# A change to a kernel

A Trainium2 kernel in raw Bass. Each change is traced through the code before it is run; then its result is given, and at the end why.

## The inputs

From the reference program:

~~~python
kernel_name = 'mk_prb_d1_jaxref_r4_b26716'
_drawn_inputs = setup_inputs
def setup_inputs(seed: int=0):
    np.random.seed(seed)
    _w = jnp.asarray
    def _L0_attn_setup():
        import jax, jax.numpy as jnp
        import numpy as np
        import math
        D_MODEL = 512
        NUM_HEADS = 16
        HEAD_DIM = D_MODEL // NUM_HEADS
        key = jax.random.key(seed)
        k_x, k_wqkv, k_bqkv, k_wo, k_bo = jax.random.split(key, 5)
        B, S = (2, 512)
        scale = 1.0 / math.sqrt(D_MODEL)
        return {'x': jax.random.normal(k_x, (B, S, D_MODEL), dtype=jnp.float32), 'w_qkv': jax.random.normal(k_wqkv, (3 * D_MODEL, D_MODEL), dtype=jnp.float32) * scale, 'b_qkv': jax.random.normal(k_bqkv, (3 * D_MODEL,), dtype=jnp.float32) * 0.01, 'w_out': jax.random.normal(k_wo, (D_MODEL, D_MODEL), dtype=jnp.float32) * scale, 'b_out': jax.random.normal(k_bo, (D_MODEL,), dtype=jnp.float32) * 0.01}
    _L0_attn_in = _L0_attn_setup()
    def _L0_ffn_setup():
        import jax, jax.numpy as jnp
        import numpy as np
        HIDDEN = 512
        INTER = 1408
        B, S = (2, 512)
        def _ternary(key, shape):
            return jax.random.randint(key, shape, -1, 2).astype(jnp.float32)
        key = jax.random.key(seed)
        ks = jax.random.split(key, 7)
        x = jax.random.normal(ks[0], (B, S, HIDDEN), dtype=jnp.float32)
        gate_w = _ternary(ks[1], (INTER, HIDDEN))
        up_w = _ternary(ks[2], (INTER, HIDDEN))
        down_w = _ternary(ks[3], (HIDDEN, INTER))
        gate_s = jax.random.uniform(ks[4], (INTER,), minval=0.01, maxval=0.1, dtype=jnp.float32)
        up_s = jax.random.uniform(ks[5], (INTER,), minval=0.01, maxval=0.1, dtype=jnp.float32)
        down_s = jax.random.uniform(ks[6], (HIDDEN,), minval=0.01, maxval=0.1, dtype=jnp.float32)
        return {'x': x, 'gate_w': gate_w, 'up_w': up_w, 'down_w': down_w, 'gate_s': gate_s, 'up_s': up_s, 'down_s': down_s}
    _L0_ffn_in = _L0_ffn_setup()
    _d = {'L0_attn_x': _L0_attn_in['x'], 'L0_attn_w_qkv': _L0_attn_in['w_qkv'], 'L0_attn_b_qkv': _L0_attn_in['b_qkv'], 'L0_attn_w_out': _L0_attn_in['w_out'], 'L0_attn_b_out': _L0_attn_in['b_out'], 'L0_ffn_gate_w': _L0_ffn_in['gate_w'], 'L0_ffn_up_w': _L0_ffn_in['up_w'], 'L0_ffn_down_w': _L0_ffn_in['down_w'], 'L0_ffn_gate_s': _L0_ffn_in['gate_s'], 'L0_ffn_up_s': _L0_ffn_in['up_s'], 'L0_ffn_down_s': _L0_ffn_in['down_s']}
    _x0 = _d['L0_attn_x']
    _d['L0_attn_x'] = jax.random.normal(jax.random.fold_in(jax.random.key(seed), 1), (16, 512, 512), dtype=_x0.dtype)
    del _x0
    return _d
def setup_inputs(seed=0):
    import zlib
    import numpy as np
    out = dict(_drawn_inputs(seed))
    spreads = {}
    factors = {'L0_attn_b_qkv': 8.0, 'L0_attn_b_out': 8.0}
    for name, (base, spread) in spreads.items():
        noise = np.random.default_rng([zlib.crc32(name.encode()), seed]).standard_normal(out[name].shape)
        drawn = base * np.exp(spread * noise) if base else spread * noise
        out[name] = jnp.asarray(drawn.astype(out[name].dtype))
    for name, factor in factors.items():
        out[name] = (out[name] * factor).astype(out[name].dtype)
    return out
~~~

## The kernel

This version passes the check below. Parts that the changes do not touch are left out, as marked.

~~~python
from contextlib import ExitStack
import math
import concourse.bass as bass
from concourse import mybir
F32 = mybir.dt.float32
F16 = mybir.dt.float16
I32 = mybir.dt.int32
ALU = mybir.AluOpType
ACT = mybir.ActivationFunctionType
AX = mybir.AxisListType.X
ABSMAX = bass.bass_isa.ReduceOp.absmax
P = 128
B, S, D = 16, 512, 512
H, HD = 16, 32
FF = 1408
EPS = 1e-5
DC = D // P
TT = S // P
NT = FF // P
QK = 2 * D // P
E3 = 3 * D
HG = P // HD
KQ = 3 * HD
MROWS = 2
KS_ROWS = KQ + MROWS
MSCALE = 1024.0
BIGHALF = 32768.0
OW = 66
HSHIFT = 2.0 ** -7
PW = 1280
POFF = [0, 512, 1024, 896]
AOFF = [(4, 0), (2, 256), (4, 128), (3, 0)]
PARTS = dict(v=3, q=3, k=3, g=2, u=2)
QK_BEFORE = {0: 1, 2: 2, 4: 3}
ITEMS = [("v", 2), ("v", 3)]
# ... lines 36 to 39 left out
STEPS = range(-1, H + 1)
PLACES = {-1: (3, 3, 2)} | {s: (2, 1, 1) for s in range(H - 1)}
def lay_out():
    parts = [(n, k) for n, (kind, _) in enumerate(ITEMS) for k in range(PARTS[kind])]
    placed, ends = {}, {}
    for step, counts in PLACES.items():
# ... lines 46 to 52 left out
PLACED, ENDS = lay_out()
def qk_count(kind, t):
    return 2 * t + (kind == "k") + 1
STACK_DMAS = 6
PER = dict(
# ... lines 58 to 70 left out
LN_SEMS = {"ln_stats", "ln_moments", "ln_vareps", "ln_norm", "ln_hi", "ln_lo", "ln_rstd", "x_loaded",
           "x_turned", "x_t_done"}
QKV, GATE, UP, OUT, DOWN = range(5)
WIDTHS = [E3, FF, FF, D, D]
CHUNKS = [DC, DC, DC, DC, NT]
WB = 512
BLOCKS = [c * w // WB for c, w in zip(CHUNKS, WIDTHS)]
FIRST_BLOCK = [sum(BLOCKS[:i]) for i in range(5)]
GROUP, LAG = 2, 4
GROUPS = [[(FIRST_BLOCK[i] + j, min(GROUP, BLOCKS[i] - j)) for j in range(0, BLOCKS[i], GROUP)]
          for i in range(5)]
MAX_COL = {QKV: 0, "hidden": 1, GATE: 2, UP: 3, OUT: 4, DOWN: 5, "bias": 6}
def groups_until(i):
    return sum(len(g) for g in GROUPS[:i + 1])
def at(b, name, n):
    return b * PER[name] + n
def block_program(nc, x, w_qkv_t, b_qkv, w_out_t, b_out, gate_t, up_t, down_t, gate_s, up_s, down_s, out):
    with ExitStack() as ctx:
        def sb(name, shape, dt=F32):
            return ctx.enter_context(nc.sbuf_tensor(name, shape, dt))
        x_t = sb("x_t", [P, DC, 2, S], F16)
        n_stack, n_v, n_p, n_h, n_o = H * S, TT * H * OW, 8 * PW, 2 * NT * S, 2 * TT * D
        n_weights = 2 * WB * sum(BLOCKS)
        memory = sb("memory", [P, n_weights + 2 * n_stack + n_v + n_p + n_h + n_o], F16)
        stage = sb("stage", [P, 2, 2, 2, S], F16)
# ... lines 96 to 99 left out
        ident = sb("ident", [P, P], F16)
        big_ident = sb("big_ident", [P, P], F16)
        future = sb("future", [P, P], F16)
        bqk = sb("bqk", [P, QK])
        gs = sb("gs", [P, NT])
        us = sb("us", [P, NT])
        tanh_scale = sb("tanh_scale", [P, NT])
        h_scale = sb("h_scale", [P, NT])
        amax = sb("amax", [P, 8])
        amax_all = sb("amax_all", [P, 8])
        two = sb("two", [P, 8])
        inv = sb("inv", [P, 8])
        cst = sb("cst", [P, 8])
        lo_block = sb("lo_block", [P, BLOCKS[GATE] + BLOCKS[UP]])
        lo_max = sb("lo_max", [P, 2])
        lo_flag = sb("lo_flag", [P, 2])
        stats = sb("stats", [P, TT, 6])
        moments = sb("moments", [P, TT, 2])
        vareps = sb("vareps", [P, TT])
# ... lines 119 to 125 left out
        ps = ctx.enter_context(nc.psum_tensor("ps", [P, 8, 512], F32))
# ... lines 127 to 133 left out
        def area(offset, n):
            return memory[:, offset:offset + n]
# ... lines 136 to 149 left out
        x_hl = area(o_p + 2 * TT * D, 2 * TT * D).rearrange("p (w t n) -> p w t n", w=2, t=TT)
        def h_t(w, f, toks=slice(0, S)):
            return h_all[:, NT - 1 - f, w, toks]
        def part_of(w, first_block, n):
            return area(2 * WB * first_block, 2 * WB * n).rearrange("p (j w n) -> p j w n", w=2, n=WB)[:, :, w, :]
        def float32_of(first_block, n):
            return area(2 * WB * (first_block + LAG), 2 * WB * n).bitcast(F32)
        def weight(i, w, chunk, cols):
            at_col = chunk * WIDTHS[i] + cols.start
            block, col = FIRST_BLOCK[i] + at_col // WB, at_col % WB
            n = cols.stop - cols.start
            assert col + n <= WB
            return memory[:, 2 * WB * block + WB * w + col:2 * WB * block + WB * w + col + n]
        sources = [w_qkv_t, gate_t, up_t, w_out_t, down_t]
        sem = {n: ctx.enter_context(nc.semaphore(n)) for n in PER}
        weights_loaded = [ctx.enter_context(nc.semaphore(f"weights_loaded{i}")) for i in range(5)]
        smalls_loaded = ctx.enter_context(nc.semaphore("smalls_loaded"))
        max_found = ctx.enter_context(nc.semaphore("max_found"))
        batch_ready = ctx.enter_context(nc.semaphore("batch_ready"))
        max_reduced = ctx.enter_context(nc.semaphore("max_reduced"))
        scaling = ctx.enter_context(nc.semaphore("scaling"))
        qkv_scaled = ctx.enter_context(nc.semaphore("qkv_scaled"))
        ffn_in_scaled = ctx.enter_context(nc.semaphore("ffn_in_scaled"))
        outs_scaled = ctx.enter_context(nc.semaphore("outs_scaled"))
        w_hi_done = ctx.enter_context(nc.semaphore("w_hi_done"))
        w_lo_done = ctx.enter_context(nc.semaphore("w_lo_done"))
        lo_found = ctx.enter_context(nc.semaphore("lo_found"))
        flags_done = ctx.enter_context(nc.semaphore("flags_done"))
        consts_done = ctx.enter_context(nc.semaphore("consts_done"))
        wait_over = {e: ctx.enter_context(nc.semaphore(f"wait_over_{e}")) for e in ("dve", "pool", "sp")}
        block = ctx.enter_context(nc.Block())
        N_CONSTS = 8
        N_QKV_SCALED = 7
        N_FFN_IN_SCALED = 4
        FFN_SPLIT_STEP = 0
        OUTS_STEP = 2
        POOL_A, POOL_B, POOL_C = 1, 4, 9
        OUTS_SPLIT = {4: (OUT, range(2)), 5: (DOWN, range(0, 2)), 6: (DOWN, range(2, 4)), 7: (DOWN, range(4, 6))}
        @block.sync
        def _(sp):
            sp.dma_start(x_in, x[0].rearrange("(t p) n -> p t n", p=P)).then_inc(sem["x_loaded"], 16)
            def load(i):
                sp.dma_start(float32_of(FIRST_BLOCK[i], BLOCKS[i]).rearrange("p (c n) -> p c n", c=CHUNKS[i]),
                             sources[i].rearrange("(c p) n -> p c n", p=P)).then_inc(weights_loaded[i], 16)
            load(QKV)
            for dst, src in [
                (bqk[:, :], b_qkv[0:2 * D].rearrange("(t p) -> p t", p=P)),
                (bv_bc[:, :], b_qkv[2 * D:E3].partition_broadcast(P)),
                (gs[:, :], gate_s.rearrange("(t p) -> p t", p=P)),
                (us[:, :], up_s.rearrange("(t p) -> p t", p=P)),
                (bout_bc[:, :], b_out.partition_broadcast(P)),
                (downs_bc[:, :], down_s.partition_broadcast(P)),
            ]:
                sp.dma_start(dst, src, allow_slow_non_contiguous=True).then_inc(smalls_loaded, 16)
            for i in (GATE, UP, OUT, DOWN):
                load(i)
            def row(b, last):
                for t in range(DC):
                    for j in range(HG):
                        name = f"stacked{j}"
                        if t:
                            sp.wait_ge(sem[name], at(b, name, 16 * STACK_DMAS * t)).then_inc(wait_over["sp"], 1)
                        for side, dst in enumerate([qs, ks]):
                            if j == 0:
                                sp.wait_ge(sem["qk_lo"], at(b, "qk_lo", 2 * t + side + 1))\
                                  .then_inc(wait_over["sp"], 1)
                            for g in range(3):
                                part = [(0, 0, 1), (0, 1, 0)][side][g]
                                sp.dma_start(dst[g * HD:(g + 1) * HD, t * HG + j, :],
                                             stage[j * HD:(j + 1) * HD, t % 2, side, part, :])\
                                  .then_inc(sem[name], 16)
                sp.wait_ge(sem["pv_ready"], at(b, "pv_ready", H))
                if not last:
                    sp.dma_start(x_in, x[b + 1].rearrange("(t p) n -> p t n", p=P)).then_inc(sem["x_loaded"], 16)
                for t in range(TT):
                    sp.dma_start(res[:, t, :], x[b].rearrange("(t p) n -> p t n", p=P)[:, t, :])\
                      .then_inc(sem["res_loaded"], 16)
                for t in range(TT):
                    sp.wait_ge(sem["out_added"], at(b, "out_added", t + 1))
                    sp.dma_start(out[b].rearrange("(t p) n -> p t n", p=P)[:, t, :], res[:, t, :])\
                      .then_inc(sem["out_stored"], 16)
            row(0, False)
            with sp.Fori(1, B - 1) as b:
                row(b, False)
            row(B - 1, True)
            sp.wait_ge(sem["out_stored"], B * PER["out_stored"])
        @block.tensor
        def _(pe):
            def mm(o, l, r, start, stop):
                return nc.tensor.matmul(o, lhsT=l, rhs=r, start=start, stop=stop, skip_group_check=True)
# ... lines 240 to 251 left out
            turn_x(0)
            pe.wait_ge(w_lo_done, groups_until(QKV))
            has_lo = {}
            def ffn_weights_ready():
                pe.wait_ge(w_lo_done, groups_until(UP))
                pe.wait_ge(flags_done, 1)
                has_lo["gate, up"] = pe.value_load(lo_flag[0:1, 0:1].bitcast(I32))
            def out_weights_ready():
                pe.wait_ge(w_lo_done, groups_until(DOWN))
                pe.wait_ge(flags_done, 2)
                has_lo["down"] = pe.value_load(lo_flag[0:1, 1:2].bitcast(I32))
            def row(b, first, last_row):
                def qk_part(bank, kind, t, k):
                    a, v = [(0, 0), (1, 0), (0, 1)][k]
                    col = (t + (DC if kind == "k" else 0)) * P
                    for c in range(DC):
                        last = mm(ps[:, bank, :], weight(QKV, a, c, slice(col, col + P)), x_t[:, c, v, :],
                                  k == 0 and c == 0, k == 2 and c == DC - 1)
                    if k == 2:
                        last.then_inc(sem["qk_ready"], 1)
                def v_part(bank, t, k):
                    a, v = [(0, 0), (1, 0), (0, 1)][k]
                    for c in range(DC):
                        last = mm(ps[:, bank, :], x_t[:, c, v, t * P:(t + 1) * P], weight(QKV, a, c, slice(2 * D, E3)),
                                  k == 0 and c == 0, k == 2 and c == DC - 1)
                    if k == 2:
                        last.then_inc(sem["v_ready"], 1)
# ... lines 279 to 347 left out
                def max_rows(s):
                    pe.wait_ge(sem["max_lo"], at(b, "max_lo", s + 1))
                    for qt in range(TT):
                        last = mm(ps[0:MROWS, 3, qt * P:(qt + 1) * P], max_hl[:, qt, :], ident[:, :], True, True)
                    last.then_inc(sem["max_rows_ready"], 1)
                def scores(s):
                    pe.wait_ge(sem["max_stored"], at(b, "max_stored", s + 1))
                    for kt in (0, 1, 3, 2):
                        w = S - kt * P
                        last = mm(ps_flat[:, POFF[kt]:POFF[kt] + w], ks[0:KS_ROWS, s, kt * P:(kt + 1) * P],
                                  qs[0:KS_ROWS, s, kt * P:S], True, True)
                    last.then_inc(sem["scores_ready"], 1)
                def values(s):
                    h = s
                    if s == 0:
                        pe.wait_ge(sem["v_lo"], at(b, "v_lo", TT))
                        pe.wait_ge(sem["ones_set"], at(b, "ones_set", 1))
                    else:
                        pe.wait_ge(sem["o_sum"], at(b, "o_sum", s))
# ... lines 367 to 442 left out
        def _(act):
            def split_hi(i, groups):
                for n in groups:
                    done = groups_until(i - 1) + n
                    if done >= 2:
                        act.wait_ge(w_lo_done, done - 1)
                    block, count = GROUPS[i][n]
                    nc.scalar.activation(part_of(0, block, count),
                                         float32_of(block, count).rearrange("p (j n) -> p j n", n=WB), ACT.Copy,
                                         scale=inv[:, MAX_COL[i]:MAX_COL[i] + 1]).then_inc(w_hi_done, 1)
            act.wait_ge(qkv_scaled, 1)
            split_hi(QKV, range(len(GROUPS[QKV])))
            def keep_x(b, first):
                if not first:
                    act.wait_ge(sem["up_ready"], at(b - 1, "up_ready", NT))
                for c in range(DC):
                    act.wait_ge(sem["x_turned"], at(b, "x_turned", c + 1))
                    nc.scalar.copy(x_t[:, c, :, :].rearrange("p w n -> p (w n)"),
                                   ps[:, 4 + c, :].bitcast(F16)).then_inc(sem["x_t_done"], 1)
            keep_x(0, True)
            act.wait_ge(qkv_scaled, N_QKV_SCALED)
            def row(b, first, last_row):
                def qk_hi(bank, kind, t):
                    n = qk_count(kind, t)
                    act.wait_ge(sem["qk_ready"], at(b, "qk_ready", n))
                    tile = t + (DC if kind == "k" else 0)
                    nc.scalar.activation(stage[:, t % 2, int(kind == "k"), 0, :], ps[:, bank, :], ACT.Identity,
                                         bias=bqk[:, tile:tile + 1]).then_inc(sem["qk_hi"], 1)
                def v_hi(t):
                    act.wait_ge(sem["v_biased"], at(b, "v_biased", t + 1))
                    if t == 0 and not (isinstance(b, int) and b == 0):
                        act.wait_ge(sem["out_stored"], at(b - 1, "out_stored", 16 * TT))
                    nc.scalar.copy(vv[:, t, :, 0:HD], hidden_tmp[:, t % 2, :].rearrange("p (h d) -> p h d", h=H))\
                        .then_inc(sem["v_hi"], 1)
                def tanh(bank, f):
                    act.wait_ge(sem["gate_ready"], at(b, "gate_ready", f + 1))
                    if f < 2:
                        act.wait_ge(sem["v_lo"], at(b, "v_lo", TT - 1 + f))
                    else:
                        act.wait_ge(sem["h_lo"], at(b, "h_lo", f - 1))
                    nc.scalar.activation(hidden_tmp[:, f % 2, :], ps[:, bank, :], ACT.Tanh,
                                         scale=tanh_scale[:, f:f + 1]).then_inc(sem["tanh_done"], 1)
                def h_hi(f):
                    act.wait_ge(sem["hidden"], at(b, "hidden", f + 1))
                    nc.scalar.copy(h_t(0, f), hidden_tmp[:, f % 2, :]).then_inc(sem["h_hi"], 1)
                def first_read(step, place):
                    for n in ENDS.get((step, place), []):
                        kind, i = ITEMS[n]
                        if kind in "qk":
                            qk_hi(6 + n % 2, kind, i)
                        elif kind == "g":
                            tanh(6 + n % 2, i)
                def second_read(step, place):
                    for n in ENDS.get((step, place), []):
                        kind, i = ITEMS[n]
                        if kind == "v":
                            v_hi(i)
                        elif kind == "u":
                            h_hi(i)
# ... lines 502 to 505 left out
                for step in STEPS:
                    nxt, val = step + 1, step - 1
                    first_read(step - 1, 2)
                    if 0 <= step < H:
                        act.wait_ge(sem["masked"], at(b, "masked", step + 1))
                        if step >= 2:
                            act.wait_ge(sem["pv_ready"], at(b, "pv_ready", step - 1))
                        nc.scalar.copy(ph[step % 2], p32[step % 2]).then_inc(sem["p_hi"], 1)
                    if 0 <= val:
                        act.wait_ge(sem["pv_ready"], at(b, "pv_ready", val + 1))
                        if val:
                            act.wait_ge(sem["o_sum"], at(b, "o_sum", val))
                        nc.scalar.copy(o_lo_sb[:, :, :], ps[:, 5, 0:TT * OW].rearrange(
                            "p (t w) -> p t w", t=TT)[:, :, HD + 2:OW]).then_inc(sem["o_lo_part"], 1)
                    if nxt < H:
                        act.wait_ge(sem["max_rows_ready"], at(b, "max_rows_ready", nxt + 1))
                        nc.scalar.copy(qs[KQ:KS_ROWS, nxt, :], ps[0:MROWS, 3, :]).then_inc(sem["max_stored"], 1)
                    first_read(step, 0)
                    second_read(step - 1, 2)
                    second_read(step, 0)
                    first_read(step, 1)
                    if nxt < H:
                        act.wait_ge(sem["scores_ready"], at(b, "scores_ready", nxt + 1))
                        if nxt >= 2:
                            act.wait_ge(sem["p_lo"], at(b, "p_lo", nxt - 1))
                        nc.scalar.activation(p32[nxt % 2], ps_flat[:, 0:PW], ACT.Exp,
                                             scale=cst[:, 0:1]).then_inc(sem["exp_done"], 1)
                    second_read(step, 1)
                    if first and step == FFN_SPLIT_STEP:
                        act.wait_ge(ffn_in_scaled, 3)
                        split_hi(GATE, range(len(GROUPS[GATE])))
                        split_hi(UP, range(len(GROUPS[UP])))
                        act.wait_ge(ffn_in_scaled, N_FFN_IN_SCALED)
                    if first and step in OUTS_SPLIT:
                        if step == min(OUTS_SPLIT):
                            act.wait_ge(outs_scaled, 3)
                        split_hi(*OUTS_SPLIT[step])
                for c in range(DC):
                    act.wait_ge(sem["attn_turned"], at(b, "attn_turned", c + 1))
                    if c == 0:
                        act.wait_ge(sem["scores_ready"], at(b, "scores_ready", H))
                    nc.scalar.copy(o_t[:, c, :, :].rearrange("p w n -> p (w n)"),
                                   ps[:, 4 + c, :].bitcast(F16)).then_inc(sem["attn_t_done"], 1)
                if not last_row:
                    keep_x(b + 1, False)
            row(0, True, False)
            with act.Fori(1, B - 1) as b:
                row(b, False, False)
            row(B - 1, False, True)
        @block.vector
        def _(dve):
            v = nc.vector
            def reduce_max(i):
                dve.wait_ge(weights_loaded[i], 16)
                v.tensor_reduce(amax[:, MAX_COL[i]:MAX_COL[i] + 1], float32_of(FIRST_BLOCK[i], BLOCKS[i]), AX,
                                ALU.max, apply_absolute_value=True)\
                    .then_inc(max_found if i == QKV else batch_ready, 1)
            def power_of_two(cols, count, done):
                v.tensor_scalar(amax_all[:, cols], amax_all[:, cols], 2.0 ** -60, None, ALU.max).then_inc(scaling, 1)
                dve.wait_ge(scaling, count + 1)
                v.tensor_scalar(two[:, cols].bitcast(I32), amax_all[:, cols].bitcast(I32), 0x7F800000, None,
                                ALU.bitwise_and).then_inc(scaling, 1)
                dve.wait_ge(scaling, count + 2)
                v.reciprocal(inv[:, cols], two[:, cols]).then_inc(done, 3)
                dve.wait_ge(done, 3)
            def split_lo(i, groups):
                for n in groups:
                    dve.wait_ge(w_hi_done, groups_until(i - 1) + n + 1)
                    block, count = GROUPS[i][n]
                    v.scalar_tensor_tensor(out=part_of(1, block, count),
                                           in0=float32_of(block, count).rearrange("p (j n) -> p j n", n=WB),
                                           scalar=inv[:, MAX_COL[i]:MAX_COL[i] + 1], in1=part_of(0, block, count),
                                           op0=ALU.mult, op1=ALU.subtract).then_inc(w_lo_done, 1)
            def find_lo(col, first_block, n, count):
                v.tensor_reduce(lo_block[:, 0:n], part_of(1, first_block, n).bitcast(I32), AX, ALU.max,
                                apply_absolute_value=True).then_inc(lo_found, 1)
                dve.wait_ge(lo_found, count + 1)
                v.tensor_reduce(lo_max[:, col:col + 1], lo_block[:, 0:n], AX, ALU.max,
                                apply_absolute_value=True).then_inc(lo_found, 1)
            def prepare_qkv():
                dve.wait_ge(smalls_loaded, 16 * 6)
                hid, bias = MAX_COL["hidden"], MAX_COL["bias"]
                v.tensor_tensor(h_scale[:, :], gs[:, :], us[:, :], ALU.mult).then_inc(max_found, 1)
                v.tensor_reduce(amax[:, bias:bias + 1], bqk[:, :], AX, ALU.max, apply_absolute_value=True)\
                    .then_inc(max_found, 1)
                v.tensor_reduce(amax[:, bias + 1:bias + 2], bv_bc[:, :], AX, ALU.max, apply_absolute_value=True)\
                    .then_inc(max_found, 1)
                dve.wait_ge(max_found, 1)
                v.tensor_reduce(amax[:, hid:hid + 1], h_scale[:, :], AX, ALU.max, apply_absolute_value=True)\
                    .then_inc(max_found, 1)
                reduce_max(QKV)
                dve.wait_ge(max_found, 5)
                v.tensor_tensor(amax[:, 0:1], amax[:, 0:1], amax[:, bias:bias + 1], ALU.max).then_inc(max_found, 1)
                dve.wait_ge(max_found, 6)
                v.tensor_tensor(amax[:, 0:1], amax[:, 0:1], amax[:, bias + 1:bias + 2], ALU.max)\
                    .then_inc(batch_ready, 1)
                dve.wait_ge(max_reduced, 1)
                power_of_two(slice(0, 2), 0, qkv_scaled)
                split_lo(QKV, range(len(GROUPS[QKV])))
                v.tensor_scalar(bqk[:, :], bqk[:, :], inv[:, 0:1], None, ALU.mult).then_inc(qkv_scaled, 1)
                v.tensor_scalar(bv_bc[:, :], bv_bc[:, :], inv[:, 0:1], None, ALU.mult).then_inc(qkv_scaled, 1)
                v.tensor_scalar(h_scale[:, :], h_scale[:, :], inv[:, hid:hid + 1], HSHIFT, ALU.mult, ALU.mult)\
                    .then_inc(qkv_scaled, 1)
                v.tensor_scalar(cst[:, 0:1], two[:, 0:1], two[:, 0:1], 1.0 / math.sqrt(HD), ALU.mult, ALU.mult)\
                    .then_inc(qkv_scaled, 1)
                dve.wait_ge(qkv_scaled, N_QKV_SCALED)
            def prepare_ffn_in():
                dve.wait_ge(max_reduced, 2)
                power_of_two(slice(2, 4), 2, ffn_in_scaled)
                v.tensor_scalar(tanh_scale[:, :], gs[:, :], two[:, 2:3], 0.5, ALU.mult, ALU.mult)\
                    .then_inc(ffn_in_scaled, 1)
                split_lo(GATE, range(len(GROUPS[GATE])))
                split_lo(UP, range(len(GROUPS[UP])))
                dve.wait_ge(w_lo_done, groups_until(UP))
                find_lo(0, FIRST_BLOCK[GATE], BLOCKS[GATE] + BLOCKS[UP], 0)
            def scale_outs():
                dve.wait_ge(max_reduced, 3)
                power_of_two(slice(4, 6), 4, outs_scaled)
                v.tensor_tensor(cst[:, 1:2], two[:, 0:1], two[:, 4:5], ALU.mult).then_inc(outs_scaled, 1)
                v.tensor_scalar(cst[:, 2:3], two[:, 1:2], two[:, 2:3], 0.5 / HSHIFT, ALU.mult, ALU.mult)\
                    .then_inc(outs_scaled, 1)
                dve.wait_ge(outs_scaled, 5)
                v.tensor_scalar(cst[:, 2:3], cst[:, 2:3], two[:, 3:4], two[:, 5:6], ALU.mult, ALU.mult)\
                    .then_inc(outs_scaled, 1)
                dve.wait_ge(outs_scaled, 6)
            def layernorm(b, first):
                dve.wait_ge(sem["x_loaded"], at(b, "x_loaded", 16))
                for t in range(TT):
                    v.bn_stats(stats[:, t, :], x_in[:, t, :]).then_inc(sem["ln_stats"], 1)
                for t in range(TT):
                    dve.wait_ge(sem["ln_stats"], at(b, "ln_stats", t + 1)).then_inc(wait_over["dve"], 1)
                    v.bn_aggr(moments[:, t, :], stats[:, t, :]).then_inc(sem["ln_moments"], 1)
                dve.wait_ge(sem["ln_moments"], at(b, "ln_moments", TT))
                v.tensor_scalar(vareps[:, :], moments[:, :, 1], EPS, None, ALU.add).then_inc(sem["ln_vareps"], 1)
            def normalise(b, t):
                dve.wait_ge(sem["ln_rstd"], at(b, "ln_rstd", 1))
                v.tensor_scalar(x_in[:, t, :], x_in[:, t, :], moments[:, t, 0:1], rstd[:, t:t + 1],
                                ALU.subtract, ALU.mult).then_inc(sem["ln_norm"], 1)
                dve.wait_ge(sem["ln_norm"], at(b, "ln_norm", t + 1))
                v.tensor_copy(x_hl[:, 0, t, :], x_in[:, t, :]).then_inc(sem["ln_hi"], 1)
                dve.wait_ge(sem["ln_hi"], at(b, "ln_hi", t + 1))
                v.tensor_tensor(x_hl[:, 1, t, :], x_in[:, t, :], x_hl[:, 0, t, :], ALU.subtract)\
                    .then_inc(sem["ln_lo"], 1)
            layernorm(0, True)
            for t in range(TT):
                normalise(0, t)
            prepare_qkv()
            def row(b, first, last_row):
                def qk_lo(bank, kind, t):
                    n = qk_count(kind, t)
                    dve.wait_ge(sem["qk_hi"], at(b, "qk_hi", n))
                    tile = t + (DC if kind == "k" else 0)
                    v.scalar_tensor_tensor(out=stage[:, t % 2, int(kind == "k"), 1, :], in0=ps[:, bank, :],
                                           scalar=bqk[:, tile:tile + 1],
                                           in1=stage[:, t % 2, int(kind == "k"), 0, :],
                                           op0=ALU.add, op1=ALU.subtract).then_inc(sem["qk_lo"], 1)
                def v_bias(bank, t):
                    dve.wait_ge(sem["v_ready"], at(b, "v_ready", t + 1))
                    if t >= 2:
                        dve.wait_ge(sem["v_lo"], at(b, "v_lo", t - 1))
                    v.tensor_tensor(hidden_tmp[:, t % 2, :], ps[:, bank, :], bv_bc[:, :], ALU.add)\
                        .then_inc(sem["v_biased"], 1)
                def v_lo(t):
                    dve.wait_ge(sem["v_hi"], at(b, "v_hi", t + 1))
                    v.tensor_tensor(vv[:, t, :, HD + 2:OW],
                                    hidden_tmp[:, t % 2, :].rearrange("p (h d) -> p h d", h=H),
                                    vv[:, t, :, 0:HD], ALU.subtract).then_inc(sem["v_lo"], 1)
                def gated(bank, f):
                    dve.wait_ge(sem["tanh_done"], at(b, "tanh_done", f + 1))
                    v.scalar_tensor_tensor(out=hidden_tmp[:, f % 2, :], in0=hidden_tmp[:, f % 2, :], scalar=1.0,
                                           in1=ps[:, bank, :], op0=ALU.add, op1=ALU.mult).then_inc(sem["gated"], 1)
                def hidden(bank, f):
                    dve.wait_ge(sem["gated"], at(b, "gated", f + 1))
                    dve.wait_ge(sem["up_ready"], at(b, "up_ready", f + 1))
                    v.scalar_tensor_tensor(out=hidden_tmp[:, f % 2, :], in0=hidden_tmp[:, f % 2, :],
                                           scalar=h_scale[:, f:f + 1], in1=ps[:, bank, :], op0=ALU.mult,
                                           op1=ALU.mult).then_inc(sem["hidden"], 1)
                def h_lo(f):
                    dve.wait_ge(sem["h_hi"], at(b, "h_hi", f + 1))
                    v.tensor_tensor(h_t(1, f), hidden_tmp[:, f % 2, :], h_t(0, f), ALU.subtract)\
                        .then_inc(sem["h_lo"], 1)
                def first_read(step, place):
                    for n in ENDS.get((step, place), []):
                        kind, i = ITEMS[n]
                        bank = 6 + n % 2
                        if kind == "v":
                            v_bias(bank, i)
                        elif kind in "qk":
                            qk_lo(bank, kind, i)
                        elif kind == "g":
                            gated(bank, i)
                        else:
                            hidden(bank, i)
                def second_read(step, place):
                    for n in ENDS.get((step, place), []):
                        kind, i = ITEMS[n]
                        if kind == "v":
                            v_lo(i)
                        elif kind == "u":
                            h_lo(i)
                def row_max(s):
                    for n, qts in enumerate([(3,), (0, 2), (1,)]):
                        dve.wait_ge(sem["max_scores_ready"], at(b, "max_scores_ready", 3 * s + n + 1))
                        for qt in qts:
                            bank, col = AOFF[qt]
                            v.tensor_reduce(minus_max[:, qt:qt + 1], ps[:, bank, col:col + (qt + 1) * P], AX,
                                            ALU.max, negate=True).then_inc(sem["block_max"], 1)
                    dve.wait_ge(sem["block_max"], at(b, "block_max", 4 * s + 4))
                    v.tensor_scalar(max_hl[:, :, 0], minus_max[:, :], 1.0 / MSCALE, None, ALU.mult)\
                        .then_inc(sem["max_hi"], 1)
                    dve.wait_ge(sem["max_hi"], at(b, "max_hi", s + 1))
                    v.scalar_tensor_tensor(out=max_hl[:, :, 1], in0=minus_max[:, :], scalar=1.0 / MSCALE,
                                           in1=max_hl[:, :, 0], op0=ALU.mult, op1=ALU.subtract)\
                        .then_inc(sem["max_lo"], 1)
                def attention_out(h):
                    o_ps = ps[:, 5, 0:TT * OW].rearrange("p (t w) -> p t w", t=TT)
                    cols = slice(h * HD, (h + 1) * HD)
                    dve.wait_ge(sem["o_lo_part"], at(b, "o_lo_part", h + 1))
                    v.reciprocal(l_recip[:, :], o_ps[:, :, HD]).then_inc(sem["o_recip"], 1)
# ... lines 725 to 728 left out
                                    l_recip[:, :].unsqueeze(2).to_broadcast([P, TT, HD]), ALU.mult)\
                        .then_inc(sem["o_norm"], 1)
                    dve.wait_ge(sem["o_norm"], at(b, "o_norm", h + 1))
                    v.tensor_copy(o_hl[:, 0, :, cols], o_tmp[:, :, :]).then_inc(sem["o_hi"], 1)
                    dve.wait_ge(sem["o_hi"], at(b, "o_hi", h + 1))
                    v.tensor_tensor(o_hl[:, 1, :, cols], o_tmp[:, :, :], o_hl[:, 0, :, cols], ALU.subtract)\
                        .then_inc(sem["o_lo"], 1)
                    dve.wait_ge(sem["o_lo"], at(b, "o_lo", h + 1))
                qk_lo(0, "q", 0)
                qk_lo(1, "k", 0)
                if first:
                    reduce_max(GATE)
                for t in range(2):
                    v_bias(4 + t, t)
                for t in range(2):
                    v_lo(t)
                for step in STEPS[:-2]:
                    nxt, val = step + 1, step - 1
                    row_max(nxt)
                    first_read(step - 1, 2)
                    second_read(step - 1, 1)
                    if 0 <= val:
                        attention_out(val)
                    first_read(step, 0)
                    second_read(step - 1, 2)
                    first_read(step, 1)
                    second_read(step, 0)
                    if first and step == -1:
                        reduce_max(UP)
                    if first and step == FFN_SPLIT_STEP:
                        prepare_ffn_in()
                    if first and step == OUTS_STEP:
                        reduce_max(OUT)
                    if first and step == OUTS_STEP + 1:
                        reduce_max(DOWN)
                    if first and step in OUTS_SPLIT:
                        if step == min(OUTS_SPLIT):
                            scale_outs()
                        split_lo(*OUTS_SPLIT[step])
                        if step == max(OUTS_SPLIT):
                            dve.wait_ge(w_lo_done, groups_until(DOWN))
                            find_lo(1, FIRST_BLOCK[DOWN], BLOCKS[DOWN], 2)
                first_read(H - 2, 2)
                second_read(H - 2, 1)
                second_read(H - 2, 2)
                attention_out(H - 2)
                def combine(t):
                    dve.wait_ge(sem["proj_ready"], at(b, "proj_ready", t + 1))
                    v.scalar_tensor_tensor(out=ffn_out[:, t, :], in0=ps[:, t, :], scalar=cst[:, 1:2],
                                           in1=ffn_out[:, t, :], op0=ALU.mult, op1=ALU.add)\
                        .then_inc(sem["both_added"], 1)
                    dve.wait_ge(sem["both_added"], at(b, "both_added", t + 1))
                    dve.wait_ge(sem["x_plus_bias"], at(b, "x_plus_bias", t + 1))
                    v.tensor_tensor(res[:, t, :], res[:, t, :], ffn_out[:, t, :], ALU.add)\
                        .then_inc(sem["out_added"], 1)
                for t in range(TT):
                    if t == 3 and not last_row:
                        for i in range(TT):
                            normalise(b + 1, i)
# ... lines 788 to 793 left out
                    if t == 0:
                        attention_out(H - 1)
                    if t == 2 and not last_row:
                        layernorm(b + 1, False)
                for t in range(TT):
                    if t == 0:
                        dve.wait_ge(sem["ffn_scaled"], at(b, "ffn_scaled", TT))
                    combine(t)
            row(0, True, False)
            with dve.Fori(1, B - 1) as b:
                row(b, False, False)
            row(B - 1, False, True)
        @block.gpsimd
        def _(pool):
# ... lines 808 to 811 left out
            g.memset(minus_half[:, :], -0.5).then_inc(consts_done, 1)
            pool.wait_ge(consts_done, 4)
            g.affine_select(out=ident[:, :], in_=ident[:, :], compare_op=ALU.not_equal, fill=1.0, base=0,
                            pattern=[[-1, P]], channel_multiplier=1).then_inc(consts_done, 1)
            g.affine_select(out=big_ident[:, :], in_=big_ident[:, :], compare_op=ALU.not_equal, fill=BIGHALF,
                            base=0, pattern=[[-1, P]], channel_multiplier=1).then_inc(consts_done, 1)
            g.affine_select(out=future[:, :], in_=future[:, :], compare_op=ALU.is_ge, fill=-BIGHALF,
                            base=0, pattern=[[-1, P]], channel_multiplier=1).then_inc(consts_done, 1)
            def all_max(cols, count):
                pool.wait_ge(batch_ready, count)
                g.partition_all_reduce(amax_all[:, cols], amax[:, cols], P, ABSMAX).then_inc(max_reduced, 1)
                pool.wait_ge(max_reduced, [1, 3, 5].index(count) + 1)
            def all_lo(col, count):
                pool.wait_ge(lo_found, count)
                g.partition_all_reduce(lo_flag[:, col:col + 1], lo_max[:, col:col + 1], P, ABSMAX)\
                    .then_inc(flags_done, 1)
                pool.wait_ge(flags_done, col + 1)
            def rstd_of(b):
                pool.wait_ge(sem["ln_vareps"], at(b, "ln_vareps", 1))
                g.tensor_tensor(rstd[:, :], vareps[:, :], minus_half[:, :], ALU.pow).then_inc(sem["ln_rstd"], 1)
            rstd_of(0)
            pool.wait_ge(consts_done, N_CONSTS - 1)
            pool.wait_ge(sem["ln_rstd"], 1)
            g.memset(ks[KQ:KS_ROWS, :, :], MSCALE).then_inc(consts_done, 1)
            pool.wait_ge(consts_done, N_CONSTS)
            all_max(slice(0, 2), 1)
            def row(b, first, last_row):
                if not (isinstance(b, int) and b == 0):
                    pool.wait_ge(sem["out_stored"], at(b - 1, "out_stored", 16 * TT))
                edge = vv[:, :, :, HD:HD + 2].rearrange("p k h w -> p (k h) w")
                pool.wait_ge(sem["x_t_done"], at(b, "x_t_done", DC)).then_inc(wait_over["pool"], 1)
                g.memset(edge[:, :, 1:2], 0.0)
                g.memset(edge[:, :, 0:1], 1.0).then_inc(sem["ones_set"], 1)
                def p_lo(s):
                    pool.wait_ge(sem["p_hi"], at(b, "p_hi", s + 1))
                    if s >= 2:
                        pool.wait_ge(sem["pv_ready"], at(b, "pv_ready", s - 1))
                    g.tensor_tensor(pl[s % 2], p32[s % 2], ph[s % 2], ALU.subtract).then_inc(sem["p_lo"], 1)
                for s in range(H + 1):
                    if first and s in (POOL_A, POOL_B, POOL_C):
                        pool.wait_ge(sem["masked"], s)
                    if first and s == POOL_A:
                        all_max(slice(2, 4), 3)
                        all_lo(0, 2)
                    if first and s == POOL_B:
                        all_max(slice(4, 6), 5)
                    if first and s == POOL_C:
                        all_lo(1, 4)
                    if s >= 1:
                        p_lo(s - 1)
                    if s < H:
                        pool.wait_ge(sem["exp_done"], at(b, "exp_done", s + 1)).then_inc(wait_over["pool"], 1)
                        blocks = p32_blocks[s % 2]
                        g.affine_select(out=blocks, in_=blocks, compare_op=ALU.is_ge, fill=0.0, base=0,
                                        pattern=[[0, 3], [1, P]], channel_multiplier=-1)
                        part = p32[s % 2][:, POFF[3]:POFF[3] + P]
                        g.affine_select(out=part, in_=part, compare_op=ALU.is_ge, fill=0.0, base=0,
                                        pattern=[[1, P]], channel_multiplier=-1).then_inc(sem["masked"], 1)
                if not last_row:
                    rstd_of(b + 1)
                for t in range(TT):
                    pool.wait_ge(sem["res_loaded"], at(b, "res_loaded", 16 * TT))
                    g.tensor_tensor(res[:, t, :], res[:, t, :], bout_bc[:, :], ALU.add)\
                        .then_inc(sem["x_plus_bias"], 1)
            row(0, True, False)
            with pool.Fori(1, B - 1) as b:
                row(b, False, False)
            row(B - 1, False, True)
def kernel(L0_attn_x, L0_attn_w_qkv, L0_attn_b_qkv, L0_attn_w_out, L0_attn_b_out, L0_ffn_gate_w, L0_ffn_up_w,
           L0_ffn_down_w, L0_ffn_gate_s, L0_ffn_up_s, L0_ffn_down_s):
# ... lines 882 to 893 left out
    args = {k: nc.dram_tensor(k, a.shape, F32, kind="ExternalInput").ap() for k, a in arrays.items()}
    out = nc.dram_tensor("out", (B, S, D), F32, kind="ExternalOutput").ap()
# ... lines 896 to 899 left out
~~~

## The check

Each version is built for the chip and then run in the instruction-level simulator with its race detector on. The run must end, and the outputs must be finite and agree with the reference within bounds. A version can fail by a data race, a semaphore race, a deadlock, NaN or inf, wrong values, a read of memory that it has not written, or a refusal by the build. The simulator fills memory that was never written with NaN and refuses most reads of bytes that still belong to an earlier tile.

## Change 1, to the kernel above

~~~diff
--- before.py
+++ after.py
@@ -106,6 +106,7 @@
         tanh_scale = sb("tanh_scale", [P, NT])
         h_scale = sb("h_scale", [P, NT])
         amax = sb("amax", [P, 8])
+        part_max = sb("part_max", [P, 4])
         amax_all = sb("amax_all", [P, 8])
         two = sb("two", [P, 8])
         inv = sb("inv", [P, 8])
@@ -164,6 +165,7 @@
         sem = {n: ctx.enter_context(nc.semaphore(n)) for n in PER}
         weights_loaded = [ctx.enter_context(nc.semaphore(f"weights_loaded{i}")) for i in range(5)]
         smalls_loaded = ctx.enter_context(nc.semaphore("smalls_loaded"))
+        part_max_found = [ctx.enter_context(nc.semaphore(f"part_max_found{i}")) for i in range(5)]
         max_found = ctx.enter_context(nc.semaphore("max_found"))
         batch_ready = ctx.enter_context(nc.semaphore("batch_ready"))
         max_reduced = ctx.enter_context(nc.semaphore("max_reduced"))
@@ -181,9 +183,12 @@
         N_CONSTS = 8
         N_QKV_SCALED = 7
         N_FFN_IN_SCALED = 4
-        FFN_SPLIT_STEP = 0
-        OUTS_STEP = 2
-        POOL_A, POOL_B, POOL_C = 1, 4, 9
+        SPLIT_AT_START = {-1: (GATE, range(0, 4)), 0: (UP, range(0, 3))}
+        SPLIT_AT_END = {-1: (GATE, range(4, 6)), 0: (UP, range(3, 6)), 5: (OUT, range(0, 1)), 6: (OUT, range(1, 2))}
+        SPLIT_AT_END |= {s: (DOWN, range(s - 7, s - 6)) for s in range(7, 11)} | {11: (DOWN, range(4, 6))}
+        FFN_FLAG_STEP = 1
+        OUT_MAX_STEP = 2
+        DOWN_MAX_STEPS = [3, 4, 5]
         OUTS_SPLIT = {4: (OUT, range(2)), 5: (DOWN, range(0, 2)), 6: (DOWN, range(2, 4)), 7: (DOWN, range(4, 6))}
         @block.sync
         def _(sp):
@@ -517,6 +522,9 @@
                             act.wait_ge(sem["o_sum"], at(b, "o_sum", val))
                         nc.scalar.copy(o_lo_sb[:, :, :], ps[:, 5, 0:TT * OW].rearrange(
                             "p (t w) -> p t w", t=TT)[:, :, HD + 2:OW]).then_inc(sem["o_lo_part"], 1)
+                    if first and step in SPLIT_AT_START:
+                        act.wait_ge(ffn_in_scaled, N_FFN_IN_SCALED)
+                        split_hi(*SPLIT_AT_START[step])
                     if nxt < H:
                         act.wait_ge(sem["max_rows_ready"], at(b, "max_rows_ready", nxt + 1))
                         nc.scalar.copy(qs[KQ:KS_ROWS, nxt, :], ps[0:MROWS, 3, :]).then_inc(sem["max_stored"], 1)
@@ -531,15 +539,10 @@
                         nc.scalar.activation(p32[nxt % 2], ps_flat[:, 0:PW], ACT.Exp,
                                              scale=cst[:, 0:1]).then_inc(sem["exp_done"], 1)
                     second_read(step, 1)
-                    if first and step == FFN_SPLIT_STEP:
-                        act.wait_ge(ffn_in_scaled, 3)
-                        split_hi(GATE, range(len(GROUPS[GATE])))
-                        split_hi(UP, range(len(GROUPS[UP])))
-                        act.wait_ge(ffn_in_scaled, N_FFN_IN_SCALED)
-                    if first and step in OUTS_SPLIT:
-                        if step == min(OUTS_SPLIT):
+                    if first and step in SPLIT_AT_END:
+                        if SPLIT_AT_END[step][0] == OUT:
                             act.wait_ge(outs_scaled, 3)
-                        split_hi(*OUTS_SPLIT[step])
+                        split_hi(*SPLIT_AT_END[step])
                 for c in range(DC):
                     act.wait_ge(sem["attn_turned"], at(b, "attn_turned", c + 1))
                     if c == 0:
@@ -555,11 +558,17 @@
         @block.vector
         def _(dve):
             v = nc.vector
-            def reduce_max(i):
+            def reduce_max(i, part, parts):
+                first, end = BLOCKS[i] * part // parts, BLOCKS[i] * (part + 1) // parts
+                col = MAX_COL[i]
                 dve.wait_ge(weights_loaded[i], 16)
-                v.tensor_reduce(amax[:, MAX_COL[i]:MAX_COL[i] + 1], float32_of(FIRST_BLOCK[i], BLOCKS[i]), AX,
-                                ALU.max, apply_absolute_value=True)\
-                    .then_inc(max_found if i == QKV else batch_ready, 1)
+                v.tensor_reduce(part_max[:, part:part + 1], float32_of(FIRST_BLOCK[i] + first, end - first), AX,
+                                ALU.max, apply_absolute_value=True).then_inc(part_max_found[i], 1)
+                if part == parts - 1:
+                    dve.wait_ge(part_max_found[i], parts)
+                    v.tensor_reduce(amax[:, col:col + 1], part_max[:, 0:parts], AX, ALU.max)\
+                        .then_inc(max_found if i == QKV else batch_ready, 1)
+                    dve.wait_ge(max_found if i == QKV else batch_ready, [5, 2, 3, 4, 5][i])
             def power_of_two(cols, count, done):
                 v.tensor_scalar(amax_all[:, cols], amax_all[:, cols], 2.0 ** -60, None, ALU.max).then_inc(scaling, 1)
                 dve.wait_ge(scaling, count + 1)
@@ -593,8 +602,7 @@
                 dve.wait_ge(max_found, 1)
                 v.tensor_reduce(amax[:, hid:hid + 1], h_scale[:, :], AX, ALU.max, apply_absolute_value=True)\
                     .then_inc(max_found, 1)
-                reduce_max(QKV)
-                dve.wait_ge(max_found, 5)
+                reduce_max(QKV, 0, 1)
                 v.tensor_tensor(amax[:, 0:1], amax[:, 0:1], amax[:, bias:bias + 1], ALU.max).then_inc(max_found, 1)
                 dve.wait_ge(max_found, 6)
                 v.tensor_tensor(amax[:, 0:1], amax[:, 0:1], amax[:, bias + 1:bias + 2], ALU.max)\
@@ -609,15 +617,12 @@
                 v.tensor_scalar(cst[:, 0:1], two[:, 0:1], two[:, 0:1], 1.0 / math.sqrt(HD), ALU.mult, ALU.mult)\
                     .then_inc(qkv_scaled, 1)
                 dve.wait_ge(qkv_scaled, N_QKV_SCALED)
-            def prepare_ffn_in():
+                reduce_max(GATE, 0, 1)
+            def scale_ffn_in():
                 dve.wait_ge(max_reduced, 2)
                 power_of_two(slice(2, 4), 2, ffn_in_scaled)
                 v.tensor_scalar(tanh_scale[:, :], gs[:, :], two[:, 2:3], 0.5, ALU.mult, ALU.mult)\
                     .then_inc(ffn_in_scaled, 1)
-                split_lo(GATE, range(len(GROUPS[GATE])))
-                split_lo(UP, range(len(GROUPS[UP])))
-                dve.wait_ge(w_lo_done, groups_until(UP))
-                find_lo(0, FIRST_BLOCK[GATE], BLOCKS[GATE] + BLOCKS[UP], 0)
             def scale_outs():
                 dve.wait_ge(max_reduced, 3)
                 power_of_two(slice(4, 6), 4, outs_scaled)
@@ -735,16 +740,27 @@
                         .then_inc(sem["o_lo"], 1)
                     dve.wait_ge(sem["o_lo"], at(b, "o_lo", h + 1))
                 qk_lo(0, "q", 0)
+                if first:
+                    reduce_max(UP, 0, 3)
                 qk_lo(1, "k", 0)
                 if first:
-                    reduce_max(GATE)
+                    reduce_max(UP, 1, 3)
                 for t in range(2):
                     v_bias(4 + t, t)
                 for t in range(2):
                     v_lo(t)
+                if first:
+                    reduce_max(UP, 2, 3)
                 for step in STEPS[:-2]:
                     nxt, val = step + 1, step - 1
                     row_max(nxt)
+                    if first and step in SPLIT_AT_START:
+                        if step == -1:
+                            scale_ffn_in()
+                        split_lo(*SPLIT_AT_START[step])
+                    if first and step == FFN_FLAG_STEP:
+                        dve.wait_ge(w_lo_done, groups_until(UP))
+                        find_lo(0, FIRST_BLOCK[GATE], BLOCKS[GATE] + BLOCKS[UP], 0)
                     first_read(step - 1, 2)
                     second_read(step - 1, 1)
                     if 0 <= val:
@@ -753,21 +769,17 @@
                     second_read(step - 1, 2)
                     first_read(step, 1)
                     second_read(step, 0)
-                    if first and step == -1:
-                        reduce_max(UP)
-                    if first and step == FFN_SPLIT_STEP:
-                        prepare_ffn_in()
-                    if first and step == OUTS_STEP:
-                        reduce_max(OUT)
-                    if first and step == OUTS_STEP + 1:
-                        reduce_max(DOWN)
-                    if first and step in OUTS_SPLIT:
-                        if step == min(OUTS_SPLIT):
-                            scale_outs()
-                        split_lo(*OUTS_SPLIT[step])
-                        if step == max(OUTS_SPLIT):
-                            dve.wait_ge(w_lo_done, groups_until(DOWN))
-                            find_lo(1, FIRST_BLOCK[DOWN], BLOCKS[DOWN], 2)
+                    if first and step == OUT_MAX_STEP:
+                        reduce_max(OUT, 0, 1)
+                    if first and step in DOWN_MAX_STEPS:
+                        reduce_max(DOWN, DOWN_MAX_STEPS.index(step), len(DOWN_MAX_STEPS))
+                    if first and step == DOWN_MAX_STEPS[-1]:
+                        scale_outs()
+                    if first and step in SPLIT_AT_END:
+                        split_lo(*SPLIT_AT_END[step])
+                    if first and step == max(SPLIT_AT_END):
+                        dve.wait_ge(w_lo_done, groups_until(DOWN))
+                        find_lo(1, FIRST_BLOCK[DOWN], BLOCKS[DOWN], 2)
                 first_read(H - 2, 2)
                 second_read(H - 2, 1)
                 second_read(H - 2, 2)
@@ -848,14 +860,16 @@
                         pool.wait_ge(sem["pv_ready"], at(b, "pv_ready", s - 1))
                     g.tensor_tensor(pl[s % 2], p32[s % 2], ph[s % 2], ALU.subtract).then_inc(sem["p_lo"], 1)
                 for s in range(H + 1):
-                    if first and s in (POOL_A, POOL_B, POOL_C):
+                    if first and s == 0:
+                        pool.wait_ge(sem["ones_set"], 1)
+                        all_max(slice(2, 4), 3)
+                    if first and s in (FFN_FLAG_STEP + 1, DOWN_MAX_STEPS[-1] + 1, max(SPLIT_AT_END) + 2):
                         pool.wait_ge(sem["masked"], s)
-                    if first and s == POOL_A:
-                        all_max(slice(2, 4), 3)
+                    if first and s == FFN_FLAG_STEP + 1:
                         all_lo(0, 2)
-                    if first and s == POOL_B:
+                    if first and s == DOWN_MAX_STEPS[-1] + 1:
                         all_max(slice(4, 6), 5)
-                    if first and s == POOL_C:
+                    if first and s == max(SPLIT_AT_END) + 2:
                         all_lo(1, 4)
                     if s >= 1:
                         p_lo(s - 1)
~~~

### Trace

1. Hunks in order.
 - `part_max` [P,4] F32 is new (16 bytes per partition).
 - Five semaphores `part_max_found` are new.
 - `SPLIT_AT_START`, `SPLIT_AT_END`, `FFN_FLAG_STEP`, `OUT_MAX_STEP` and `DOWN_MAX_STEPS` replace `FFN_SPLIT_STEP`, `OUTS_STEP` and `POOL_*`; `OUTS_SPLIT` stays.
 - ACT: `split_hi` is spread over steps -1, 0 and 5 to 11.
 - DVE: `reduce_max` works by parts. GATE moves into `prepare_qkv`, UP moves before the step loop, OUT stays at step 2, and DOWN moves to steps 3 to 5. `find_lo(0)` moves to step 1 and `find_lo(1)` to the end of step 11.
 - Pool: `all_max` runs at s=0 and s=6, `all_lo` at s=2 and s=13.

2. Geometry. BLOCKS = 12, 11, 11, 4, 11; FIRST_BLOCK = 0, 12, 23, 34, 38; `groups_until` = 6, 12, 18, 20, 26. One block is 1024 fp16, one slot. The float32 form of block j sits in slot j+4.

3. Do the split ranges cover every group once, in order? GATE 0..3 and 4..5 at step -1; UP 0..2 and 3..5 at step 0; OUT 0 at step 5 and 1 at step 6; DOWN 0, 1, 2, 3 at steps 7 to 10 and 4, 5 at step 11. `range(s - 7, s - 6)` gives 0 at s=7 and 3 at s=10. The counts reach 12, 18, 20 and 26, and both engines use the same dictionaries.

4. Can a split overwrite float32 data still needed? UP group 0 (done=12) writes slots 23, 24, which held blocks 19, 20 of GATE groups 3 and 4 (global 9 and 10). `act.wait_ge(w_lo_done, done - 1)` waits for 11, so global groups 0..10 are over. Group 13 writes 25, 26 (blocks 21, 22, global groups 10 and 11) and waits for 12. DOWN group 0 (global 20) writes 38, 39, held by OUT blocks 34, 35 (global 18), and waits for 19. The lag holds. The maxima: GATE and UP are reduced before any GATE split; OUT's slots 38..41 are read at step 2, before global group 20; DOWN's slots 42..52 are read by step 5, and the first DOWN split is at step 7.

5. DOWN's float32 reaches slots 49..52, beyond the weights' 49 slots. Does the later split meet the area's next user? The layout lines are left out; `h_t` indexing `NT - 1 - f` suggests `h_all` follows, with f=7 in slot 52 and f=10 in slot 49. Parts: v 6, q/k 18, g/u 44, total 68 = 8 + 15·4. If every q/k item precedes f=7, u7 is part index 55, which is step 11 place 2. Its `hidden` is `first_read(11, 2)` on DVE in step 12. The last `split_lo` is at the end of step 11, followed by `dve.wait_ge(w_lo_done, groups_until(DOWN))`. ACT's `h_hi(7)` waits `hidden` >= 8, hence after that. f=8 to 10 are later still. u6 goes to slot 53, outside the data. This closes exactly, provided the hidden layout is as inferred.

6. `part_max`. QKV: one part, `part_max_found[0]` 1, then the amax reduce makes `max_found` 5: the earlier increments are h_scale, bias, bv and hid, four in all. The wait list gives 5. GATE increments `batch_ready` to 2 and is waited, since the QKV chain gave 1. UP parts cover blocks 0..3, 3..7, 7..11 in columns 0, 1, 2; the third waits 3, reduces three written columns and waits `batch_ready` 3. OUT 4 and DOWN 5 likewise. Each final wait completes the read of `part_max` before column 0 is rewritten. Nothing else touches columns 0 and 1 between DOWN's steps 3 and 5. The partial values are absolute, so plain max is enough. The operands are SBUF fp32 on DVE, which is legal.

7. First Pool reduction. Pool reaches s=0 after `x_t_done` and the memsets. `all_max(slice(2, 4), 3)` waits `batch_ready` 3, produced before DVE's step loop and independent of Pool's later work. It gives `max_reduced` 2 and waits for index 1 + 1 = 2. DVE at step -1 finishes `row_max(0)` and then waits `max_reduced` 2. No cycle. `power_of_two(slice(2, 4), 2, ...)` uses scaling counts 3 and 4, and `ffn_in_scaled` reaches 3, then 4 with tanh_scale. ACT's wait for 4 covers both inv and tanh_scale.

8. Step -1 by hand. ACT waits 4, then splits GATE hi 0..3 with DVE lo alternating; DVE is already past `row_max(0)`. ACT then waits `max_rows_ready` 1, which follows from `max_lo` 1. `v_hi(2)` waits `v_biased` 3, issued by DVE after its split. ACT runs exp(0) and `v_hi(3)`, then hi 4, 5. DVE's lo 4, 5 come after `v_bias(3)`, and `v_lo(3)` waits until step 0. No mutual wait.

9. Step 0. ACT needs `masked` 1, from Pool s=0 after exp 0; Pool is past its reduction. ACT copies p_hi, then splits UP 0..2. DVE is past `row_max(1)`, whose PE input is not tied to ACT's later `max_stored`. At the end both split UP 3..5, with q1 (part 8) already read at place 0. `w_lo_done` becomes 18.

10. Step 1, the flag. DVE does `row_max(2)`, waits 18 of its own increments, then `find_lo`. Pool at s=2 waits `masked` 2, from its s=1 iteration on exp 1 (ACT step 0), then `lo_found` 2, and `flags_done` becomes 1. Can PE block first? The first gate part is index 12, step 1 place 0. If PE waited for the flag before issuing the maxima for head 2, `row_max(2)` would never finish. The order in PE's loop and the place of `ffn_weights_ready` are left out. DVE's loop puts `row_max(nxt)` ahead of every read of place 0, which fits a PE order with those maxima first, but this remains open.

11. Outer scaling. At the end of DVE step 5, part 2 gives `batch_ready` 5 and `scale_outs` waits `max_reduced` 3. Pool at s=6 needs `masked` 6, from exp_done 6, which ACT issues in step 4. It runs `all_max` before `p_lo(5)`, so DVE is released. ACT at steps 5 and 6 waits `outs_scaled` 3. Scaling counts are 5 and 6. DOWN's hi needs no further wait, as the same inv batch was awaited for OUT.

12. Second flag. `find_lo(1, ..., 2)` waits `lo_found` 3 and ends at 4. Reuse of `lo_block` after the first reduction is ordered: Pool waited `lo_found` 2 before `max_reduced` 3, which DVE awaited. Pool s=13 waits `masked` 13, from s=12, then 4. `out_weights_ready` needs 26 and flag 2; its caller is left out. The output projections come after attention, past this point. `OUTS_SPLIT` has no printed user now; a hidden user keyed to step 7 could hang, and nothing printed shows one.

13. Removed waits. The `masked` 1 wait of `POOL_A` is gone; at s=0 the `ones_set` wait drains the memsets instead. The `ffn_in_scaled` 3 wait is subsumed by 4. The SBUF total cannot be formed, and the new tensor holds 16 bytes per partition. The Trainium skill's overview gives 256 semaphores on the core, of which some are reserved; five more are a small addition.

14. Weighing. No race or wrong count appears in printed lines. The riskiest new access is the step 11 read of slots 50..52 against `h_hi(7)`, closed by `dve.wait_ge(w_lo_done, groups_until(DOWN))` ahead of `hidden` 8. The remaining risk is a hang through PE's unseen flag placement. The forecast is a pass.

Verdict before the run: it passes the check (chance of passing: 82 in 100).

### Result

The version passed the check.

## Why change 1 passed

A near version deadlocked:

~~~text
DeadlockException: Deadlock detected!
simulate(): machine quiescent with 46 timeline(s) still parked — deadlock:
  core 0 I-1079: parked on SemWait { wait: SyncWait { sync_type: semaphore, id: 147, ant_name: Some("p_lo"), wait_mode: sem_ge_imm, wait_value: Some(6), wait_reg: None }, receive_overhead_ns: 29 }
  core 0 I-1096: parked on DeviceAcqui
~~~

From that version to this one:

~~~diff
--- before.py
+++ after.py
@@ -770,6 +770,4 @@
                     first_read(step, 1)
                     second_read(step, 0)
-                    if first and step in SPLIT_AT_END:
-                        split_lo(*SPLIT_AT_END[step])
                     if first and step == OUT_MAX_STEP:
                         reduce_max(OUT, 0, 1)
@@ -778,4 +776,6 @@
                     if first and step == DOWN_MAX_STEPS[-1]:
                         scale_outs()
+                    if first and step in SPLIT_AT_END:
+                        split_lo(*SPLIT_AT_END[step])
                     if first and step == max(SPLIT_AT_END):
                         dve.wait_ge(w_lo_done, groups_until(DOWN))
~~~

The fragile place is the end of DVE step 5, where scaling and the first OUT split share one step. ACT runs `act.wait_ge(outs_scaled, 3)` before `split_hi` of OUT group 0. DVE's `split_lo` of that group waits `w_hi_done` 19. The third DOWN maximum and `scale_outs()` must therefore precede `split_lo(*SPLIT_AT_END[step])` on DVE's queue, and in this version they do.

The near version put `split_lo` first. DVE then waited for ACT's 19th high half, while ACT waited for `outs_scaled`, which only `scale_outs()` further down DVE's program increments. `reduce_max(DOWN, 2, 3)` was also stranded, so `batch_ready` stayed at 4. Pool at s=6 waits for 5 in `all_max`, ahead of `p_lo(5)`. That leaves `p_lo` at 5, matching the message's parked wait for 6. The waiter is likely PE's values for head 5, whose lines are left out: ACT's own wait for 6 comes only in step 6. The DVE and ACT pair is read from the code; the message's printed part does not name it. The deciding rule comes from the code: an engine cannot wait for a result that depends on its own later instruction. The kernel before the change kept `scale_outs()` ahead of `split_lo(*OUTS_SPLIT[step])`.

On a chip. No chip run of this version is shown, and a pass in the simulator leaves that open.

The trace in hindsight. The forecast was right. Step 11 decided it: it followed `batch_ready` 5, Pool's `all_max` before `p_lo(5)`, and ACT's wait for `outs_scaled` 3. It never stated that DVE's `split_lo` for step 5 stands after `scale_outs()`, the order the near version breaks, so the main risk was closed only in part. Step 5 rested on an inferred memory layout and item order; steps 10 and 12 left PE's flag reads open. The pass settles in the simulator that those placements and the unused `OUTS_SPLIT` do not hang this version. Step 14 ranked the slot reuse as riskiest, though the near version's run shows how fragile the step 5 order is.

To carry over. When paired splits are spread over loop steps, check in every step where scaling and a split coincide that the engine producing the scale does so before it waits for the other engine's half.
